# Query-block order 1, 2, 3, 0 across attention, output projection and FFN, with rescheduled Q/K projections and row-max transposes

A Trainium2 kernel in Tile, reviewed for correctness before it was run.

## The reference

~~~python
import numpy as np
import jax
import jax.numpy as jnp
def _softmax(x, axis=-1):
    return jax.nn.softmax(x, axis=axis)
def _gelu(x):
    return jax.nn.gelu(x, approximate=True)
def _silu(x):
    return jax.nn.silu(x)
def _sigmoid(x):
    return jax.nn.sigmoid(x)
def _layernorm(x, axis=-1, eps=1e-05):
    m = jnp.mean(x, axis=axis, keepdims=True)
    v = jnp.var(x, axis=axis, keepdims=True)
    return (x - m) / jnp.sqrt(v + eps)
def _scatter_add(tgt, idx, src, axis=0):
    return tgt.at[idx].add(src)
def _segment_sum(src, seg, n):
    return jax.ops.segment_sum(src, seg, n)
kernel_name = 'mk_prb_d1_jaxref_r4_515a58'
def setup_inputs(seed: int=0):
    np.random.seed(seed)
    _w = jnp.asarray
    def _L0_attn_setup():
        import jax, jax.numpy as jnp
        import numpy as np
        E2M1_GRID = jnp.array([0.0, 0.5, 1.0, 1.5, 2.0, 3.0, 4.0, 6.0], dtype=jnp.float32)
        E2M1_MIDS = (E2M1_GRID[1:] + E2M1_GRID[:-1]) / 2.0
        FP4_MAX = 6.0
        FP8_E4M3_MAX = 448.0
        def nvfp4_quant_dequant(w):
            O, I = w.shape
            w16 = w.reshape(O, I // 128, 8, 16)
            amax128 = jnp.max(jnp.abs(w16), axis=(-2, -1))
            outer = amax128 / (FP4_MAX * FP8_E4M3_MAX)
            outer = jnp.where(outer > 0, outer, 1.0)
            amax16 = jnp.max(jnp.abs(w16), axis=-1)
            inner = amax16 / FP4_MAX / outer[..., None]
            inner = inner.astype(jnp.float8_e4m3fn).astype(jnp.float32)
            scale = outer[..., None] * inner
            safe = jnp.where(scale > 0, scale, 1.0)[..., None]
            code = w16 / safe
            a = jnp.abs(code)
            idx = jnp.searchsorted(E2M1_MIDS, a)
            q = E2M1_GRID[idx] * jnp.sign(code)
            return (q * scale[..., None]).reshape(O, I)
        key = jax.random.key(seed)
        k0, k1, k2 = jax.random.split(key, 3)
        B, S, H = (2, 512, 512)
        hidden_states = jax.random.normal(k0, (B, S, H), dtype=jnp.float32)
        w_qkv = jax.random.normal(k1, (3 * H, H), dtype=jnp.float32) * 0.023
        w_o = jax.random.normal(k2, (H, H), dtype=jnp.float32) * 0.023
        w_qkv = nvfp4_quant_dequant(w_qkv)
        w_o = nvfp4_quant_dequant(w_o)
        return {'hidden_states': hidden_states, 'w_qkv': w_qkv, 'w_o': w_o}
    _L0_attn_in = _L0_attn_setup()
    def _L0_ffn_setup():
        import jax, jax.numpy as jnp
        import numpy as np
        BLOCK_SIZE = 32
        HIDDEN_SIZE = 512
        MLP_DIM = 4096
        NVFP4_LUT = jnp.array([0.0, 0.5, 1.0, 1.5, 2.0, 3.0, 4.0, 6.0, 0.0, -0.5, -1.0, -1.5, -2.0, -3.0, -4.0, -6.0], dtype=jnp.float32)
        def dequant_nvfp4(W_packed, scales, block=BLOCK_SIZE):
            N = W_packed.shape[0]
            low = W_packed & 15
            high = W_packed >> 4 & 15
            idx = jnp.stack([low, high], axis=-1).reshape(N, -1)
            vals = NVFP4_LUT[idx]
            K = vals.shape[1]
            vals = vals.reshape(N, K // block, block) * scales[:, :, None]
            return vals.reshape(N, K)
        key = jax.random.key(seed)
        ks = jax.random.split(key, 7)
        x = jax.random.normal(ks[0], (4, 32, HIDDEN_SIZE), dtype=jnp.float32)
        gate_W_packed = jax.random.randint(ks[1], (MLP_DIM, HIDDEN_SIZE // 2), 0, 64, dtype=jnp.int32)
        gate_scales = jax.random.uniform(ks[2], (MLP_DIM, HIDDEN_SIZE // BLOCK_SIZE), dtype=jnp.float32) * 0.1 + 0.001
        up_W_packed = jax.random.randint(ks[3], (MLP_DIM, HIDDEN_SIZE // 2), 0, 64, dtype=jnp.int32)
        up_scales = jax.random.uniform(ks[4], (MLP_DIM, HIDDEN_SIZE // BLOCK_SIZE), dtype=jnp.float32) * 0.1 + 0.001
        down_W_packed = jax.random.randint(ks[5], (HIDDEN_SIZE, MLP_DIM // 2), 0, 64, dtype=jnp.int32)
        down_scales = jax.random.uniform(ks[6], (HIDDEN_SIZE, MLP_DIM // BLOCK_SIZE), dtype=jnp.float32) * 0.1 + 0.001
        return {'x': x, 'gate_W_packed': gate_W_packed, 'gate_scales': gate_scales, 'up_W_packed': up_W_packed, 'up_scales': up_scales, 'down_W_packed': down_W_packed, 'down_scales': down_scales}
    _L0_ffn_in = _L0_ffn_setup()
    _d = {'L0_attn_hidden_states': _L0_attn_in['hidden_states'], 'L0_attn_w_qkv': _L0_attn_in['w_qkv'], 'L0_attn_w_o': _L0_attn_in['w_o'], 'L0_ffn_gate_W_packed': _L0_ffn_in['gate_W_packed'], 'L0_ffn_gate_scales': _L0_ffn_in['gate_scales'], 'L0_ffn_up_W_packed': _L0_ffn_in['up_W_packed'], 'L0_ffn_up_scales': _L0_ffn_in['up_scales'], 'L0_ffn_down_W_packed': _L0_ffn_in['down_W_packed'], 'L0_ffn_down_scales': _L0_ffn_in['down_scales']}
    _x0 = _d['L0_attn_hidden_states']
    _d['L0_attn_hidden_states'] = jax.random.normal(jax.random.fold_in(jax.random.key(seed), 1), (1, 2048, 512), dtype=_x0.dtype)
    del _x0
    return _d
def reference(L0_attn_hidden_states, L0_attn_w_qkv, L0_attn_w_o, L0_ffn_gate_W_packed, L0_ffn_gate_scales, L0_ffn_up_W_packed, L0_ffn_up_scales, L0_ffn_down_W_packed, L0_ffn_down_scales):
    def _L0_attn_ref(hidden_states, w_qkv, w_o):
        import jax, jax.numpy as jnp
        import numpy as np
        E2M1_GRID = jnp.array([0.0, 0.5, 1.0, 1.5, 2.0, 3.0, 4.0, 6.0], dtype=jnp.float32)
        E2M1_MIDS = (E2M1_GRID[1:] + E2M1_GRID[:-1]) / 2.0
        FP4_MAX = 6.0
        FP8_E4M3_MAX = 448.0
        def nvfp4_quant_dequant(w):
            O, I = w.shape
            w16 = w.reshape(O, I // 128, 8, 16)
            amax128 = jnp.max(jnp.abs(w16), axis=(-2, -1))
            outer = amax128 / (FP4_MAX * FP8_E4M3_MAX)
            outer = jnp.where(outer > 0, outer, 1.0)
            amax16 = jnp.max(jnp.abs(w16), axis=-1)
            inner = amax16 / FP4_MAX / outer[..., None]
            inner = inner.astype(jnp.float8_e4m3fn).astype(jnp.float32)
            scale = outer[..., None] * inner
            safe = jnp.where(scale > 0, scale, 1.0)[..., None]
            code = w16 / safe
            a = jnp.abs(code)
            idx = jnp.searchsorted(E2M1_MIDS, a)
            q = E2M1_GRID[idx] * jnp.sign(code)
            return (q * scale[..., None]).reshape(O, I)
        B, S, H = hidden_states.shape
        num_heads = 16
        head_dim = H // num_heads
        qkv = jnp.einsum('bsh,oh->bso', hidden_states, w_qkv)
        qkv = qkv.reshape(B, S, 3, num_heads, head_dim)
        qkv = jnp.transpose(qkv, (2, 0, 3, 1, 4))
        q, k, v = (qkv[0], qkv[1], qkv[2])
        scale = 1.0 / jnp.sqrt(jnp.float32(head_dim))
        scores = jnp.einsum('bhqd,bhkd->bhqk', q, k) * scale
        causal = jnp.tril(jnp.ones((S, S), dtype=bool))
        scores = jnp.where(causal, scores, jnp.finfo(scores.dtype).min)
        probs = jax.nn.softmax(scores, axis=-1)
        attn = jnp.einsum('bhqk,bhkd->bhqd', probs, v)
        attn = jnp.transpose(attn, (0, 2, 1, 3)).reshape(B, S, H)
        return jnp.einsum('bsh,oh->bso', attn, w_o)
    def _L0_ffn_ref(x, gate_W_packed, gate_scales, up_W_packed, up_scales, down_W_packed, down_scales):
        import jax, jax.numpy as jnp
        import numpy as np
        BLOCK_SIZE = 32
        HIDDEN_SIZE = 512
        MLP_DIM = 4096
        NVFP4_LUT = jnp.array([0.0, 0.5, 1.0, 1.5, 2.0, 3.0, 4.0, 6.0, 0.0, -0.5, -1.0, -1.5, -2.0, -3.0, -4.0, -6.0], dtype=jnp.float32)
        def dequant_nvfp4(W_packed, scales, block=BLOCK_SIZE):
            N = W_packed.shape[0]
            low = W_packed & 15
            high = W_packed >> 4 & 15
            idx = jnp.stack([low, high], axis=-1).reshape(N, -1)
            vals = NVFP4_LUT[idx]
            K = vals.shape[1]
            vals = vals.reshape(N, K // block, block) * scales[:, :, None]
            return vals.reshape(N, K)
        B, S, H = x.shape
        xt = x.reshape(B * S, H)
        Wg = dequant_nvfp4(gate_W_packed, gate_scales)
        Wu = dequant_nvfp4(up_W_packed, up_scales)
        Wd = dequant_nvfp4(down_W_packed, down_scales)
        gate = jnp.einsum('th,nh->tn', xt, Wg)
        up = jnp.einsum('th,nh->tn', xt, Wu)
        gelu = jnp.tanh(0.7978845608028654 * (gate + 0.044715 * gate ** 3)) * gate * 0.5 + gate * 0.5
        inter = gelu * up
        out = jnp.einsum('tn,hn->th', inter, Wd)
        return out.reshape(B, S, H)
    x = L0_attn_hidden_states
    xn = _layernorm(x, axis=-1)
    x = x + _L0_attn_ref(xn, L0_attn_w_qkv, L0_attn_w_o) + _L0_ffn_ref(xn, L0_ffn_gate_W_packed, L0_ffn_gate_scales, L0_ffn_up_W_packed, L0_ffn_up_scales, L0_ffn_down_W_packed, L0_ffn_down_scales)
    return x
_drawn_inputs = setup_inputs
def setup_inputs(seed=0):
    import zlib
    import numpy as np
    out = dict(_drawn_inputs(seed))
    spreads = {}
    factors = {'L0_attn_w_qkv': 8.0, 'L0_attn_w_o': 8.0}
    for name, (base, spread) in spreads.items():
        noise = np.random.default_rng([zlib.crc32(name.encode()), seed]).standard_normal(out[name].shape)
        drawn = base * np.exp(spread * noise) if base else spread * noise
        out[name] = jnp.asarray(drawn.astype(out[name].dtype))
    for name, factor in factors.items():
        out[name] = (out[name] * factor).astype(out[name].dtype)
    return out
~~~

## The kernel before

This version passed the check below.

~~~python
import math
from contextlib import ExitStack
import concourse.bass as bass
import concourse.tile as tile
from concourse import mybir
from concourse._compat import with_exitstack
from concourse.masks import make_causal_mask, make_identity
F16 = mybir.dt.float16
BF16 = mybir.dt.bfloat16
F32 = mybir.dt.float32
F32R = mybir.dt.float32r
I32 = mybir.dt.int32
AF = mybir.ActivationFunctionType
ALU = mybir.AluOpType
AX = mybir.AxisListType
PSUM = bass.MemoryType.PSUM
P = 128
S = 2048
H = 512
HEADS = 16
D = H // HEADS
NT = S // P
TB = 512
NTB = S // TB
NK = H // P
NOG = H // P
NP = HEADS // 2
FF = 4096
GN = 512
NG = FF // GN
NC = GN // P
EPS = 1e-5
MASKED = -3.0e38
SPLIT = 2.0**-12
HIGH = 0xFFFFF000 - (1 << 32)
TRUE = 2.0**14
HIGH_SCALE = (1.0 + SPLIT) * TRUE
MIXED_SCALE = -TRUE / SPLIT
STEPS = NTB * (NTB + 1) * 2
@with_exitstack
def block_kernel(
    ctx: ExitStack,
    tc: tile.TileContext,
    x: bass.AP,
    w_qk: bass.AP,
    w_v: bass.AP,
    w_o: bass.AP,
    packed: bass.AP,
    scales: bass.AP,
    out: bass.AP,
):
    nc = tc.nc
    const = ctx.enter_context(tc.tile_pool(name="const", bufs=1))
    ident = const.tile([P, P], F32, tag="ident", name="ident")
    make_identity(nc, ident)
    mask_qk = const.tile([P, TB], F32, tag="mask_qk", name="mask_qk")
    nc.vector.memset(mask_qk[:, : TB - P], 0.0)
    make_causal_mask(nc, mask_qk[:, TB - P :], mask_val=MASKED)
    ident_h = const.tile([P, P], BF16, tag="ident_h", name="ident_h")
    nc.vector.tensor_copy(ident_h, ident)
    ones_h = const.tile([P, P], BF16, tag="ones_h", name="ones_h")
    nc.vector.memset(ones_h, 1.0)
    ones = const.tile([P, D], F32, tag="ones", name="ones")
    nc.vector.memset(ones, 1.0)
    late = ctx.enter_context(tc.tile_pool(name="late", bufs=1, side="right"))
    aT = [
        [late.tile([P, TB], F32, tag=f"aT{og}_{b}", name=f"aT{og}_{b}") for b in range(NTB)]
        for og in range(NOG)
    ]
    norm_stack = ExitStack()
    norm = norm_stack.enter_context(tc.tile_pool(name="norm", bufs=1, side="right"))
    xnT = [norm.tile([P, NK, TB], F32, tag=f"xnT{b}", name=f"xnT{b}") for b in range(NTB)]
    with (
        tc.manual_schedule(),
        tc.tile_pool(name="small", bufs=4) as small,
        tc.tile_pool(name="wa", bufs=2) as wa,
        tc.tile_pool(name="vals", bufs=1) as vals,
        tc.tile_pool(name="qk", bufs=10) as qkp,
        tc.tile_pool(name="tops", bufs=6) as topsp,
        tc.tile_pool(name="neg", bufs=8) as negp,
        tc.tile_pool(name="probs", bufs=4) as probs,
        tc.tile_pool(name="sums", bufs=5) as sump,
        tc.tile_pool(name="clip", bufs=2) as clipp,
        tc.tile_pool(name="ps_s", bufs=3, space=PSUM) as ps_s,
        tc.tile_pool(name="ps_t", bufs=3, space=PSUM) as ps_t,
        tc.tile_pool(name="ps_m", bufs=1, space=PSUM) as ps_m,
    ):
        turn = [0]
        def spare(dtype, name):
            i = (turn[0] + 1) % 2
            return ps_m.tile([P, TB], dtype, tag=f"m{i}", name=name)
        v = [vals.tile([P, 4, H], F32, tag=f"v{b}", name=f"v{b}") for b in range(NTB)]
        parts = [vals.tile([P, 4, P], BF16, tag=f"parts{i}", name=f"parts{i}") for i in range(4)]
        for i in range(4):
            nc.gpsimd.memset(parts[i], 0.0)
        def load_qk(og):
            w = wa.tile([P, NK, 2, P], F32, tag="wqk", name=f"wqk{og}")
            nc.sync.dma_start(out=w, in_=w_qk[og].rearrange("p (k a o) -> p k a o", k=NK, a=2))
            return w
        qT, kT = {}, {}
        def project(og, b, which):
            for _ in project_halves(og, b, which):
                pass
        def project_halves(og, b, which):
            w = wqk[og]
            ps = spare(F32, f"ps_qk{og}_{b}_{which}")
            for k in range(NK):
                nc.tensor.matmul(
                    ps,
                    lhsT=w[:, k, which, :],
                    rhs=xnT[b][:, k, :],
                    start=(k == 0),
                    stop=(k == NK - 1),
                )
                if k == 1:
                    yield
            t = qkp.tile([P, TB], F32, tag=f"qk{which}", name=f"qk{which}_{og}_{b}")
            (qT, kT)[which][og, b] = t
            if which == 0:
                nc.scalar.activation(t, ps, AF.Copy, scale=1.0 / math.sqrt(D))
            else:
                nc.scalar.copy(t, ps)
            yield
        units, steps = [], []
        for qb in range(NTB):
            units += [(qb, i, c) for i in range(4) for c in range(qb)]
            units += [(qb, i, qb) for i in reversed(range(4))]
            steps += [(qb, kt) for kt in range(4 * qb + 4)]
        left = {(p, qb): 4 * (qb + 1) for p in range(NP) for qb in range(NTB)}
        tops, negs = {}, {}
        def rows_of(p, h):
            j = 2 * (p % 2) + h
            return slice(D * j, D * (j + 1))
        def tile_of(pool, name):
            return pool.tile([P, TB], F32, tag="s" if pool is ps_s else "t", name=name)
        def score_rows(p, n, pool):
            qb, i, c = units[n]
            w = TB if c < qb else (i + 1) * P
            tiles = []
            for h in range(2):
                rows = rows_of(p, h)
                ps = tile_of(pool, f"ps_s{p}_{n}_{h}")
                nc.tensor.matmul(
                    ps[:, :w],
                    lhsT=qT[p // 2, qb][rows, i * P : (i + 1) * P],
                    rhs=kT[p // 2, c][rows, :w],
                    start=True,
                    stop=True,
                )
                tiles.append(ps)
            return tiles
        def maxima(p, n, tiles):
            qb, i, c = units[n]
            if (p, qb) not in tops:
                tops[p, qb] = topsp.tile([P, 4, 2, NTB], F32, tag="tops", name=f"tops{p}_{qb}")
            w = TB if c < qb else (i + 1) * P
            for h, ps in enumerate(tiles):
                top = tops[p, qb][:, i, h, c : c + 1]
                if c == qb:
                    nc.vector.tensor_tensor_reduce(
                        ps[:, :w], ps[:, :w], mask_qk[:, TB - w :], 1.0, MASKED,
                        ALU.add, ALU.max, top,
                    )
                else:
                    nc.vector.tensor_reduce(top, ps[:, :w], AX.X, ALU.max)
            left[p, qb] -= 1
            if left[p, qb] == 0:
                split(p, qb)
        due, tick = [], [0]
        def split(p, qb):
            negm = negp.tile([P, 4, 2], F32, tag="negm", name=f"negm{p}_{qb}")
            nc.vector.tensor_reduce(
                negm, tops[p, qb][:, :, :, : qb + 1], AX.X, ALU.max, negate=True
            )
            buf = parts[2 * (p % 2) + qb % 2]
            part = buf.rearrange("p i (h w) -> p i h w", h=4)[:, :, 2 * (p % 2) : 2 * (p % 2) + 2]
            for j in range(3):
                nc.gpsimd.tensor_copy(part[:, :, :, j], negm)
                if j < 2:
                    nc.gpsimd.tensor_tensor(negm, negm, part[:, :, :, j], ALU.subtract)
            due.append((tick[0] + 4, p, qb, buf))
        def rows_from_parts():
            _, p, qb, buf = due.pop(0)
            og, half = p // 2, slice(64 * (p % 2), 64 * (p % 2 + 1))
            if p < 2:
                pt = ps_t.tile([P, TB], BF16, tag="t", name=f"pm{p}_{qb}")
            else:
                pt = spare(BF16, f"pm{p}_{qb}")
            for i in range(4):
                nc.tensor.transpose(pt[:, i * P : (i + 1) * P], buf[:, i, :], ident_h)
            if (og, qb) not in negs:
                negs[og, qb] = negp.tile([P, TB], BF16, tag="neg", name=f"neg{og}_{qb}")
            nc.scalar.copy(negs[og, qb][half], pt[half])
        def rows_when_due():
            if due and tick[0] >= due[0][0]:
                rows_from_parts()
            tick[0] += 1
        def score_cols(p, n, pool):
            qb, kt = steps[n]
            c0 = max(0, kt - 4 * qb) * P
            tiles = []
            for h in range(2):
                first = rows_of(p, h).start
                rows = slice(first, first + 3)
                ps = tile_of(pool, f"ps_t{p}_{n}_{h}")
                nc.tensor.matmul(
                    ps[:, c0:],
                    lhsT=ones_h[rows, :],
                    rhs=negs[p // 2, qb][rows, c0:],
                    start=True,
                    stop=False,
                )
                tiles.append(ps)
            return tiles
        def add_scores(p, n, tiles):
            qb, kt = steps[n]
            c0 = max(0, kt - 4 * qb) * P
            for h, ps in enumerate(tiles):
                rows = rows_of(p, h)
                nc.tensor.matmul(
                    ps[:, c0:],
                    lhsT=kT[p // 2, kt // 4][rows, (kt % 4) * P : (kt % 4 + 1) * P],
                    rhs=qT[p // 2, qb][rows, c0:],
                    start=False,
                    stop=True,
                )
        def exponentials(p, n, tiles):
            qb, kt = steps[n]
            c0 = max(0, kt - 4 * qb) * P
            prob = probs.tile([P, 2, TB], F32, tag="prob", name=f"prob{p}_{n}")
            if kt < 4 * qb:
                for h, ps in enumerate(tiles):
                    nc.scalar.activation(prob[:, h, :], ps, AF.Exp)
                return prob
            clip = clipp.tile([P, 2, P], F32, tag="clip", name=f"clip{p}_{n}")
            for h, ps in enumerate(tiles):
                nc.scalar.activation(clip[:, h], ps[:, c0 : c0 + P], AF.Relu, scale=-1.0)
                if c0 + P < TB:
                    nc.scalar.activation(prob[:, h, c0 + P :], ps[:, c0 + P :], AF.Exp)
            diag = prob[:, :, c0 : c0 + P]
            nc.scalar.activation(diag, clip, AF.Exp, scale=-1.0)
            nc.gpsimd.affine_select(
                out=diag,
                in_=diag,
                compare_op=ALU.is_ge,
                fill=0.0,
                base=0,
                pattern=[[0, 2], [1, P]],
                channel_multiplier=-1,
            )
            return prob
        avs, sums = {}, {}
        def attend(p, n, prob):
            qb, kt = steps[n]
            if kt == 0:
                turn[0] = (NTB * p + qb) % 2 if p < NP - 2 else p % 2
                avs[p, qb] = ps_m.tile([P, TB], F32, tag=f"m{turn[0]}", name=f"av{p}_{qb}")
            av = avs[p, qb]
            c0 = max(0, kt - 4 * qb) * P
            for h in range(4):
                head = 2 * p + h % 2
                nc.tensor.matmul(
                    av[D * h : D * (h + 1), c0:],
                    lhsT=v[kt // 4][:, kt % 4, D * head : D * (head + 1)] if h < 2 else ones,
                    rhs=prob[:, h % 2, c0:],
                    start=(kt == 0),
                    stop=(kt == 4 * qb + 3),
                )
            if kt == 4 * qb + 3:
                full.append((p, qb))
        full, invert = [], []
        def keep_attention():
            p, qb = full.pop(0)
            av = avs[p, qb]
            og, half = p // 2, slice(64 * (p % 2), 64 * (p % 2 + 1))
            if p % 2 == 0:
                sums[og, qb] = sump.tile([P, TB], F32, tag="sums", name=f"sums{og}_{qb}")
            nc.scalar.copy(aT[og][qb][half], av[:64])
            nc.vector.tensor_copy(sums[og, qb][half], av[64:])
            if p % 2 == 1:
                invert.extend((og, qb, i) for i in range(4))
        def normalize_attention():
            og, qb, i = invert.pop(0)
            part = sums[og, qb][:, i * P : (i + 1) * P]
            nc.vector.reciprocal(part, part)
            dst = aT[og][qb][:, i * P : (i + 1) * P]
            nc.gpsimd.tensor_tensor(dst, dst, part, ALU.mult)
        wqk = {0: None}
        with (
            tc.tile_pool(name="x", bufs=1) as xp,
            tc.tile_pool(name="xn", bufs=2) as xnp,
        ):
            xs = []
            for t in range(NT):
                xt = xp.tile([P, H], F32, tag=f"x{t % 8}", name=f"x{t}")
                nc.sync.dma_start(out=xt, in_=x[t * P : (t + 1) * P, :])
                xs.append(xt)
                if t == 3:
                    wqk[0] = load_qk(0)
                    wv = xp.tile([P, NK, H], F32, tag="wv", name="wv")
                    nc.sync.dma_start(out=wv, in_=w_v.rearrange("p (k o) -> p k o", k=NK))
            wqk[1] = load_qk(1)
            mvs, rstds = {}, {}
            def statistics(b, first=0, n=4):
                key = f"{b}_{first}"
                mv = small.tile([P, n, 2], F32, tag="mv", name=f"mv{key}")
                for i in range(n):
                    st = small.tile([P, 6], F32, tag="st", name=f"st{key}_{i}")
                    nc.vector.bn_stats(st, xs[4 * b + first + i])
                    nc.vector.bn_aggr(mv[:, i, :], st)
                ve = small.tile([P, n], F32, tag="ve", name=f"ve{key}")
                nc.vector.tensor_scalar(ve, mv[:, :, 1], EPS, None, ALU.add)
                sd = small.tile([P, n], F32, tag="sd", name=f"sd{key}")
                nc.scalar.activation(sd, ve, AF.Sqrt)
                q = small.tile([P, n], F32, tag="q", name=f"q{key}")
                nc.vector.reciprocal(q, sd)
                nc.vector.tensor_tensor(q, q, ve, ALU.mult)
                nc.vector.tensor_tensor(q, q, sd, ALU.add)
                nc.vector.tensor_scalar(q, q, 0.5, None, ALU.mult)
                rstd = small.tile([P, n], F32, tag="rstd", name=f"rstd{key}")
                nc.vector.reciprocal(rstd, q)
                for i in range(n):
                    mvs[b, first + i], rstds[b, first + i] = mv[:, i, 0:1], rstd[:, i : i + 1]
            xns = {}
            def normalize(b, i):
                xn = xnp.tile([P, NK, 8, 16], F32, tag="xn", name=f"xn{b}_{i}")
                nc.vector.tensor_scalar(
                    xn,
                    xs[4 * b + i].rearrange("p (b r k) -> p k r b", b=16, r=8),
                    mvs[b, i],
                    rstds[b, i],
                    ALU.subtract,
                    ALU.mult,
                )
                xns[b, i] = xn
            def flip(b, i):
                bank = i % 2 if b == 0 else b < 3
                pt = ps_m.tile([P, TB], F32, tag=f"m{int(bank)}", name=f"ptx{b}_{i}")
                xn = xns.pop((b, i))
                for k in range(NK):
                    nc.tensor.transpose(
                        pt[:, k * P : (k + 1) * P], xn[:, k].rearrange("p r b -> p (r b)"), ident
                    )
                nc.scalar.copy(
                    xnT[b][:, :, i * P : (i + 1) * P],
                    pt.rearrange("p (k t) -> p k t", k=NK),
                )
            def value_halves(t):
                ps = ps_m.tile([P, H], F32, tag="m0", name=f"ps_v{t}")
                for k in range(NK):
                    nc.tensor.matmul(
                        ps,
                        lhsT=xnT[t // 4][:, k, (t % 4) * P : (t % 4 + 1) * P],
                        rhs=wv[:, k, :],
                        start=(k == 0),
                        stop=(k == NK - 1),
                    )
                    if k == 1:
                        yield
                nc.scalar.copy(v[t // 4][:, t % 4, :], ps)
                yield
            for i in range(4):
                if i % 2 == 0:
                    statistics(0, i, 2)
                normalize(0, i)
                flip(0, i)
            later = [(1, b, which) for b in range(NTB) for which in range(2)]
            n = 0
            for b in range(NTB):
                if b + 1 < NTB:
                    statistics(b + 1)
                    normalize(b + 1, 0)
                project(0, b, 0)
                project(0, b, 1)
                for i in range(4):
                    if b + 1 < NTB:
                        flip(b + 1, i)
                    full_width = [value_halves(4 * b + i)] * 2
                    if b >= 2:
                        full_width += [project_halves(*later.pop(0))] * 2
                    for j in range(b + 1):
                        rows_when_due()
                        tiles = [score_rows(0, n, ps_s), score_rows(1, n, ps_t)]
                        for p in range(2):
                            maxima(p, n, tiles[p])
                        if j == 0 and i < 3 and b + 1 < NTB:
                            normalize(b + 1, i + 1)
                        n += 1
                        for _ in range(-(-len(full_width) // (b + 1 - j))):
                            next(full_width.pop(0))
        places = (70, 72, 74, 76, 9, 10, 18, 20)
        pending, waiting = [], False
        for m in range((NP - 2) * STEPS):
            p, n = divmod(m, STEPS)
            ahead = p + 3 if p % 2 == 0 else p + 1
            og, own = p // 2, m % (2 * STEPS)
            rows_when_due()
            ps = score_cols(p, n, ps_t)
            ps_max = score_rows(ahead, n, ps_s)
            add_scores(p, n, ps)
            if len(pending) == 2:
                attend(*pending.pop(0))
            prob = exponentials(p, n, ps)
            maxima(ahead, n, ps_max)
            if waiting:
                keep_attention()
            waiting = bool(full)
            pending.append((p, n, prob))
            qb, kt = steps[n]
            if invert and kt < 4 * qb:
                normalize_attention()
            if own in places:
                i = places.index(own)
                ahead_og = og + 2 if i < 4 else og + 1
                if (i < 4 or og > 0) and ahead_og < NOG:
                    project(ahead_og, i // 2, i % 2)
            if og + 2 < NOG and own == 20:
                wqk[og + 2] = load_qk(og + 2)
        while due:
            rows_from_parts()
        for n in range(STEPS):
            two = [score_cols(NP - 2, n, ps_t), score_cols(NP - 1, n, ps_s)]
            for i in range(2):
                add_scores(NP - 2 + i, n, two[i])
            for _ in range(2):
                attend(*pending.pop(0))
            for i in range(2):
                pending.append((NP - 2 + i, n, exponentials(NP - 2 + i, n, two[i])))
            while full:
                keep_attention()
            if invert:
                normalize_attention()
        while pending:
            attend(*pending.pop(0))
        while full:
            keep_attention()
        while invert:
            normalize_attention()
    lmp = ctx.enter_context(tc.tile_pool(name="lm", bufs=1, reuse_waits="tile"))
    accp = ctx.enter_context(tc.tile_pool(name="acc", bufs=1, reuse_waits="tile"))
    wdp = ctx.enter_context(tc.tile_pool(name="wd", bufs=2, reuse_waits="tile"))
    stage = ctx.enter_context(tc.tile_pool(name="stage", bufs=3, reuse_waits="tile"))
    tp = ctx.enter_context(tc.tile_pool(name="deq", bufs=2, reuse_waits="tile"))
    gup = ctx.enter_context(tc.tile_pool(name="gu", bufs=4, reuse_waits="tile"))
    ps_f = ctx.enter_context(tc.tile_pool(name="ps_f", bufs=8, space=PSUM))
    def bank(name):
        return ps_f.tile([P, TB], F32, tag="f", name=name)
    W = 2 * P
    def load_words(g, m, j):
        words = packed[g].rearrange("p (m c n) -> p m c n", m=3, c=2)[:, m]
        scale = scales[g].rearrange("b (m n) -> b m n", m=3)[:, m]
        pk = stage.tile([P, W], I32, tag="pk", name=f"pk{g}_{m}_{j}")
        if m < 2:
            cols = slice(j * P, (j + 1) * P)
            nc.sync.dma_start(out=pk.rearrange("p (c n) -> p c n", c=2), in_=words[:, :, cols])
        else:
            cols = slice((j % 2) * W, (j % 2 + 1) * W)
            nc.sync.dma_start(out=pk, in_=words[:, j // 2, cols])
        n = cols.stop - cols.start
        sc = stage.tile([P, W], F32, tag="sc", name=f"sc{g}_{m}_{j}")
        for r in range(8):
            nc.sync.dma_start(out=sc[16 * r : 16 * (r + 1), :n], in_=scale[:, cols])
        return pk, sc
    gu, wd = {}, {}
    def piece(g, m, j, staged):
        key = f"{g}_{m}_{j}"
        pk, sc = staged
        code = tp.tile([P, W], I32, tag="code", name=f"code{key}")
        nc.vector.tensor_scalar(code, pk, 0xFF, None, ALU.bitwise_and)
        yield 0.29
        spread = tp.tile([P, W], I32, tag="spread", name=f"spread{key}")
        nc.vector.scalar_tensor_tensor(
            spread, code, 12, code, ALU.logical_shift_left, ALU.bitwise_or
        )
        yield 0.43
        y = tp.tile([P, W], I32, tag="code", name=f"y{key}")
        nc.vector.tensor_scalar(
            y, spread, 9, 0x0E000E00, ALU.logical_shift_left, ALU.bitwise_and
        )
        yield 0.29
        nc.vector.tensor_scalar(
            spread, spread, 12, 0x80008000 - (1 << 32), ALU.logical_shift_left, ALU.bitwise_and
        )
        yield 0.29
        mag = tp.tile([P, W], I32, tag="mag", name=f"mag{key}")
        mag16 = mag.bitcast(F16)
        nc.vector.tensor_tensor(mag, y, spread, ALU.bitwise_or)
        if m == 2:
            cols = slice((j % 2) * W, (j % 2 + 1) * W)
            for nib in range(2):
                c = 2 * (j // 2) + nib
                if (g, c) not in wd:
                    wd[g, c] = wdp.tile([P, H], F32, tag=f"wd{nib}", name=f"wd{g}_{c}")
                codes = mag16.rearrange("p (n nib) -> p nib n", nib=2)[:, nib]
                nc.gpsimd.tensor_tensor(wd[g, c][:, cols], codes, sc, ALU.mult)
            yield 0.43
            return
        w = tp.tile([P, NK, P], F32, tag="w", name=f"w{key}")
        for c in range(2):
            nc.gpsimd.tensor_tensor(
                w[:, 2 * c : 2 * c + 2],
                mag16.rearrange("p (c n nib) -> p c nib n", c=2, nib=2)[:, c],
                sc[:, :P].unsqueeze(1).to_broadcast([P, 2, P]),
                ALU.mult,
            )
        yield 0.43
        yield None
        parts = gup.tile([P, 3, NK, P], F32R, tag="gu", name=f"gu{key}")
        high = tp.tile([P, NK, P], F32, tag="high", name=f"high{key}")
        nc.vector.tensor_scalar(high.bitcast(I32), w.bitcast(I32), HIGH, None, ALU.bitwise_and)
        nc.gpsimd.tensor_tensor(parts[:, 1], w, high, ALU.subtract)
        nc.scalar.activation(parts[:, 2], high, AF.Copy, scale=SPLIT)
        nc.scalar.copy(parts[:, 0], high)
        nc.gpsimd.tensor_tensor(
            parts[:, 2], parts[:, 2].bitcast(F32), parts[:, 1].bitcast(F32), ALU.subtract
        )
        gu[g, m, j] = parts
        yield 0.43
    pieces = [(0, 0, 0), (0, 1, 0), (0, 2, 0)]
    for g in range(NG):
        for j in range(0, NC, 2):
            pieces += [(g, 0, j + 1), (g, 1, j + 1), (g, 2, j + 1)]
            h, i = (g, j + 2) if j + 2 < NC else (g + 1, 0)
            if h < NG:
                pieces += [(h, 0, i), (h, 1, i), (h, 2, i)]
    staged = []
    def fetch():
        if pieces:
            staged.append((pieces[0], load_words(*pieces.pop(0))))
    def weights():
        rest, made = None, 0
        while True:
            if made < limit[0]:
                key, words = staged.pop(0)
                ops = piece(*key, words)
                for i, cost in enumerate(ops):
                    if cost is None:
                        break
                    yield cost
                    if i == 3 and rest is not None:
                        yield from rest
                        rest = None
                fetch()
                made += 1
                if key[1] < 2:
                    rest = ops
            else:
                if rest is not None:
                    yield from rest
                    rest = None
                yield None
    work = weights()
    budget, limit = [0.0], [3]
    def advance(us):
        budget[0] = min(budget[0] + us, us + 0.3)
        while budget[0] > 0:
            cost = next(work)
            if cost is None:
                return
            budget[0] -= cost
    def need(made):
        while not made():
            assert next(work) is not None
    lm = [lmp.tile([P, 2, NK, TB], F32R, tag=f"lm{b}", name=f"lm{b}") for b in range(NTB)]
    xh = {}
    def end(rest):
        if rest is not None:
            for _ in rest:
                pass
    def token_rest(b, k):
        x, low, mixed = xnT[b][:, k], lm[b][:, 0, k], lm[b][:, 1, k]
        high = tp.tile([P, TB], F32, tag="high", name=f"highx{b}_{k}")
        nc.vector.tensor_scalar(high.bitcast(I32), x.bitcast(I32), HIGH, None, ALU.bitwise_and)
        nc.gpsimd.tensor_tensor(low, x, high, ALU.subtract)
        yield
        nc.vector.scalar_tensor_tensor(
            mixed, high, SPLIT, low.bitcast(F32), ALU.mult, ALU.subtract
        )
        nc.scalar.activation(low, low.bitcast(F32), AF.Copy, scale=1.0 / SPLIT)
    def token_high(b, k):
        xh[b, k] = late.tile([P, TB], F32R, tag=f"aT{k}_{b}", name=f"xh{b}_{k}")
        nc.vector.scalar_tensor_tensor(
            xh[b, k], lm[b][:, 0, k].bitcast(F32), -SPLIT, xnT[b][:, k], ALU.mult, ALU.add
        )
    with tc.manual_schedule():
        wo = []
        for og in range(0, NOG, 2):
            t = gup.tile([P, 3, NK, P], F32, tag="gu", name=f"wo{og}")
            for i in range(2):
                wo.append(t[:, i].rearrange("p k o -> p (k o)"))
                nc.sync.dma_start(out=wo[og + i], in_=w_o[og + i])
        acc = [accp.tile([P, H], F32, tag=f"acc{t}", name=f"acc{t}") for t in range(NT)]
        for t in range(NT):
            nc.sync.dma_start(out=acc[t], in_=x[t * P : (t + 1) * P, :])
            if t in (1, 2, 3):
                fetch()
        tokens = None
        for t in range(NT):
            po = bank(f"po{t}")
            for og in range(NOG):
                nc.tensor.matmul(
                    po,
                    lhsT=aT[og][t // 4][:, (t % 4) * P : (t % 4 + 1) * P],
                    rhs=wo[og],
                    start=(og == 0),
                    stop=(og == NOG - 1),
                )
            nc.vector.tensor_tensor(acc[t], acc[t], po, ALU.add)
            end(tokens)
            tokens = token_rest(t // 4, t % 4)
            next(tokens)
            if t >= 4:
                token_high(t // 4 - 1, t % 4)
            if t >= 3:
                advance(0.9)
        need(lambda: (0, 0, 0) in gu and (0, 1, 0) in gu)
        end(tokens)
        for k in range(NK):
            token_high(NTB - 1, k)
        norm_stack.close()
        ip = ctx.enter_context(
            tc.tile_pool(name="inter", bufs=10, side="right", reuse_waits="tile")
        )
        ep = ctx.enter_context(tc.tile_pool(name="elem", bufs=2, side="right", reuse_waits="tile"))
        def combine(ps, dst, name):
            t = ep.tile([P, TB], F32, tag="t", name=f"t{name}")
            nc.scalar.activation(t, ps[0], AF.Copy, scale=HIGH_SCALE)
            nc.vector.scalar_tensor_tensor(dst, ps[1], MIXED_SCALE, t, ALU.mult, ALU.add)
        def products(g, m, j, b):
            ps = [bank(f"gu{g}_{m}_{j}_{b}_{i}") for i in range(2)]
            parts = gu[g, m, j]
            for k in range(NK):
                for dst, i, mov, start, stop in (
                    (ps[0], 0, xh[b, k], k == 0, False),
                    (ps[0], 1, lm[b][:, 0, k], False, k == NK - 1),
                    (ps[1], 2, lm[b][:, 1, k], k == 0, k == NK - 1),
                ):
                    nc.tensor.matmul(dst, lhsT=parts[:, i, k], rhs=mov, start=start, stop=stop)
            return ps
        inters = {}
        def gate_and_up(g, j, b):
            name = f"{g}_{j}_{b}"
            need(lambda: (g, 0, j) in gu and (g, 1, j) in gu)
            ps = products(g, 0, j, b)
            down()
            gate = ep.tile([P, TB], F32, tag="gate", name=f"gate{name}")
            combine(ps, gate, f"g{name}")
            nc.scalar.activation(gate, gate, AF.Gelu_apprx_tanh)
            advance(0.5)
            add()
            ps = products(g, 1, j, b)
            down()
            advance(0.8)
            inter = ip.tile([P, TB], F32, tag="inter", name=f"inter{name}")
            combine(ps, inter, f"u{name}")
            nc.vector.tensor_tensor(inter, gate, inter, ALU.mult)
            inters[g, j, b] = inter
            if j % 2 == 1:
                downs.extend((g, j, 4 * b + i) for i in range(4))
            add()
            advance(1.4)
        downs, adds = [], []
        def down():
            if not downs:
                return
            g, j, t = downs.pop(0)
            po = bank(f"pd{g}_{j}_{t}")
            for c in (j - 1, j):
                nc.tensor.matmul(
                    po,
                    lhsT=inters[g, c, t // 4][:, (t % 4) * P : (t % 4 + 1) * P],
                    rhs=wd[g, c],
                    start=(c == j - 1),
                    stop=(c == j),
                )
            adds.append((g, j, t, po))
        def add():
            if not adds:
                return
            g, j, t, po = adds.pop(0)
            nc.vector.scalar_tensor_tensor(acc[t], po, TRUE, acc[t], ALU.mult, ALU.add)
            if (g, j) == (NG - 1, NC - 1):
                nc.sync.dma_start(out=out[t * P : (t + 1) * P, :], in_=acc[t])
        for g in range(NG):
            for j in range(NC):
                for b in range(NTB):
                    limit[0] = min(3 * (NC * g + j + 2), 3 * NC * NG)
                    gate_and_up(g, j, b)
        while downs:
            down()
            add()
def _arranged(a):
    import numpy as np
    x = np.asarray(a["L0_attn_hidden_states"]).reshape(S, H)
    w = np.asarray(a["L0_attn_w_qkv"])
    w_qk = w[: 2 * H].reshape(2, NOG, P, 16, 8, 4)
    w_qk = w_qk.transpose(1, 4, 3, 5, 0, 2).reshape(NOG, P, NK * 2 * P)
    w_v = w[2 * H :].reshape(H, 16, 8, 4).transpose(2, 1, 3, 0).reshape(P, NK * H)
    w_o = np.asarray(a["L0_attn_w_o"]).T.reshape(NOG, P, H)
    def wide(w):
        w = np.asarray(w).reshape(NG, 16, 8, 4, 16, 8, 2)
        return w.transpose(0, 5, 4, 6, 3, 2, 1).reshape(NG, P, 2 * GN)
    def wide_scales(s):
        return np.asarray(s).reshape(NG, 16, 8, 4, 16).transpose(0, 4, 3, 2, 1).reshape(NG, 16, GN)
    wd = np.asarray(a["L0_ffn_down_W_packed"]).reshape(H, NG, 16, 8, 2)
    wd = wd.transpose(1, 3, 2, 4, 0).reshape(NG, P, 2 * H)
    sd = np.asarray(a["L0_ffn_down_scales"]).reshape(H, NG, 16).transpose(1, 2, 0)
    packed = np.concatenate(
        [wide(a["L0_ffn_gate_W_packed"]), wide(a["L0_ffn_up_W_packed"]), wd], axis=2
    )
    scales = np.concatenate(
        [wide_scales(a["L0_ffn_gate_scales"]), wide_scales(a["L0_ffn_up_scales"]), sd], axis=2
    )
    named = {
        "x": x, "w_qk": w_qk, "w_v": w_v, "w_o": w_o, "packed": packed, "scales": scales
    }
    return {n: np.ascontiguousarray(v) for n, v in named.items()}
def kernel(**inputs):
    import concourse.bacc as bacc
    from concourse.bass_utils import run_bass_kernel_spmd
    arrays = _arranged(inputs)
    nc = bacc.Bacc("TRN2", target_bir_lowering=False, num_devices=1, dynamic_dma_scratch_size=1024)
    args = [
        nc.dram_tensor(n, v.shape, mybir.dt.from_np(v.dtype), kind="ExternalInput").ap()
        for n, v in arrays.items()
    ]
    out = nc.dram_tensor("out", (S, H), F32, kind="ExternalOutput").ap()
    with tile.TileContext(nc) as tc:
        block_kernel(tc, *args, out)
    r = run_bass_kernel_spmd(nc, [arrays], core_ids=[0])
    return r.results[0]["out"].reshape(1, S, H)
~~~

## The change

The change visits the query blocks as `ORDER = (1, 2, 3, 0)` instead of 0 to 3, so that each head pair ends on its shortest block. The maxima units, the attention steps, the output projection, the token splitting and the FFN all follow that order. The Q and K projections move to new steps, so each tile is ready just before its first use. The flush of pending row maxima before the last two head pairs is replaced by the usual delayed handling inside their loop.

~~~diff
--- before.py
+++ after.py
@@ -35,8 +35,9 @@
 HIGH = 0xFFFFF000 - (1 << 32)
 TRUE = 2.0**14
 HIGH_SCALE = (1.0 + SPLIT) * TRUE
 MIXED_SCALE = -TRUE / SPLIT
+ORDER = (1, 2, 3, 0)
 STEPS = NTB * (NTB + 1) * 2
 @with_exitstack
 def block_kernel(
     ctx: ExitStack,
@@ -120,10 +121,11 @@
                 nc.scalar.activation(t, ps, AF.Copy, scale=1.0 / math.sqrt(D))
             else:
                 nc.scalar.copy(t, ps)
             yield
-        units, steps = [], []
-        for qb in range(NTB):
+        units, steps, first = [], [], {}
+        for qb in ORDER:
+            first[qb] = len(units)
             units += [(qb, i, c) for i in range(4) for c in range(qb)]
             units += [(qb, i, qb) for i in reversed(range(4))]
             steps += [(qb, kt) for kt in range(4 * qb + 4)]
         left = {(p, qb): 4 * (qb + 1) for p in range(NP) for qb in range(NTB)}
@@ -364,10 +366,10 @@
                     statistics(0, i, 2)
                 normalize(0, i)
                 flip(0, i)
             later = [(1, b, which) for b in range(NTB) for which in range(2)]
-            n = 0
             for b in range(NTB):
+                n = first[b]
                 if b + 1 < NTB:
                     statistics(b + 1)
                     normalize(b + 1, 0)
                 project(0, b, 0)
@@ -387,9 +389,10 @@
                             normalize(b + 1, i + 1)
                         n += 1
                         for _ in range(-(-len(full_width) // (b + 1 - j))):
                             next(full_width.pop(0))
-        places = (70, 72, 74, 76, 9, 10, 18, 20)
+        places = {66: (0, 1), 68: (1, 1), 70: (1, 0)}
+        places_own = {5: (2, 1), 6: (2, 0), 14: (3, 1), 16: (3, 0), 26: (0, 0)}
         pending, waiting = [], False
         for m in range((NP - 2) * STEPS):
             p, n = divmod(m, STEPS)
             ahead = p + 3 if p % 2 == 0 else p + 1
@@ -408,18 +411,16 @@
             pending.append((p, n, prob))
             qb, kt = steps[n]
             if invert and kt < 4 * qb:
                 normalize_attention()
-            if own in places:
-                i = places.index(own)
-                ahead_og = og + 2 if i < 4 else og + 1
-                if (i < 4 or og > 0) and ahead_og < NOG:
-                    project(ahead_og, i // 2, i % 2)
+            if own in places and og + 2 < NOG:
+                project(og + 2, *places[own])
+            if own in places_own and og > 0 and og + 1 < NOG:
+                project(og + 1, *places_own[own])
             if og + 2 < NOG and own == 20:
                 wqk[og + 2] = load_qk(og + 2)
-        while due:
-            rows_from_parts()
         for n in range(STEPS):
+            rows_when_due()
             two = [score_cols(NP - 2, n, ps_t), score_cols(NP - 1, n, ps_s)]
             for i in range(2):
                 add_scores(NP - 2 + i, n, two[i])
             for _ in range(2):
@@ -589,14 +590,15 @@
             for i in range(2):
                 wo.append(t[:, i].rearrange("p k o -> p (k o)"))
                 nc.sync.dma_start(out=wo[og + i], in_=w_o[og + i])
         acc = [accp.tile([P, H], F32, tag=f"acc{t}", name=f"acc{t}") for t in range(NT)]
-        for t in range(NT):
+        order = [4 * b + i for b in ORDER for i in range(4)]
+        for n, t in enumerate(order):
             nc.sync.dma_start(out=acc[t], in_=x[t * P : (t + 1) * P, :])
-            if t in (1, 2, 3):
+            if n in (1, 2, 3):
                 fetch()
         tokens = None
-        for t in range(NT):
+        for n, t in enumerate(order):
             po = bank(f"po{t}")
             for og in range(NOG):
                 nc.tensor.matmul(
                     po,
@@ -608,16 +610,16 @@
             nc.vector.tensor_tensor(acc[t], acc[t], po, ALU.add)
             end(tokens)
             tokens = token_rest(t // 4, t % 4)
             next(tokens)
-            if t >= 4:
-                token_high(t // 4 - 1, t % 4)
-            if t >= 3:
+            if n >= 4:
+                token_high(ORDER[n // 4 - 1], n % 4)
+            if n >= 3:
                 advance(0.9)
         need(lambda: (0, 0, 0) in gu and (0, 1, 0) in gu)
         end(tokens)
         for k in range(NK):
-            token_high(NTB - 1, k)
+            token_high(ORDER[-1], k)
         norm_stack.close()
         ip = ctx.enter_context(
             tc.tile_pool(name="inter", bufs=10, side="right", reuse_waits="tile")
         )
@@ -682,9 +684,9 @@
             if (g, j) == (NG - 1, NC - 1):
                 nc.sync.dma_start(out=out[t * P : (t + 1) * P, :], in_=acc[t])
         for g in range(NG):
             for j in range(NC):
-                for b in range(NTB):
+                for b in ORDER:
                     limit[0] = min(3 * (NC * g + j + 2), 3 * NC * NG)
                     gate_and_up(g, j, b)
         while downs:
             down()
~~~

## The check

The check is the build for the chip, then a run in the instruction-level simulator with its race detector on. The run must end, and the outputs must be finite and agree with the reference within bounds. The ways it can end:

A. it passes
B. a data race: two accesses to the same memory (SBUF, PSUM or DRAM) that nothing orders, a PSUM bank conflict among them
C. a semaphore race: a wait that different increments can meet, or an increment or clear that is not ordered with a wait and can change what the wait sees
D. deadlock or hang: instructions wait on each other for ever, whether the build finds the cycle, the simulator stops, or the run times out
E. NaN or inf turns up in an output or on the way
F. wrong values: finite, but they differ from the reference by more than the check allows
G. a read of memory that was never written or still holds another tile's data, or an access out of bounds
H. the build refuses the kernel: no space, an operand or instruction that the hardware rules do not allow, or a check of the builder such as low-precision accumulation
I. the chip stops the program with an error

## The review, before the run

**Unit indexing.** `first` is {1: 0, 2: 8, 3: 20, 0: 36}. The prologue still walks b = 0..3 and consumes 4(b+1) units from `first[b]`, which matches `units`. The `first` inside `score_cols` and `statistics` is local. Safe.

**Q/K production against use.**
- Block 1 of the next group needs q1 and k0 at n=0 and k1 at n=4. They are made at own = 70, 66 and 68 of the previous group.
- q2 is needed at n=8 (made at 6) and k2 at 16 (made at 5).
- q3 is needed at 20 (made at 16) and k3 at 32 (made at 14).
- q0 is needed at 36 (made at 26).
- `load_qk` at own 20 precedes 66.
- Slots peak at 9 for `qk1` and 8 for `qk0`, against `bufs=10`. Safe.

**parts, negs, tops, sums.** Block parity runs 1, 0, 1, 0, so `parts[2 * (p % 2) + qb % 2]` still alternates, and each buffer is transposed before it is refilled. `negs` holds at most two groups of four in 8 slots. `sums` stays within 5, even though no normalization runs during block 0 in the main loop.

**PSUM banks m0/m1, main loop.** `turn[0] = (NTB * p + qb) % 2` still alternates 1, 0, 1, 0. A row transpose runs five steps after its `split`: n = 12, 24, 40 and 44. The previous `av` is evacuated at n = 10, 22, 38 and 42. The projections at own 5, 6, 14, 16, 26, 66, 68 and 70 also fall after the evacuation. Safe.

**PSUM banks m0/m1, last loop.** This is the place that deserves the least trust. The old code emptied `due` before this loop; now `rows_when_due()` runs inside it.
- Pair 6 is scanned during p=5. Its block 3 splits at m=235 and is popped at tail n=0. There `turn` is 0, so `spare` gives m1, and (5,3) left m1 at m=238. That one is fine.
- Pair 6, block 0 splits at m=239. `due.append((tick[0] + 4, ...))` runs after that step's tick increment. With 40 prologue calls the tick is 280 and the entry is due at 284, which is tail n=4.
- At tail n=1, `attend` starts both accumulators with `p % 2`: `av6_1` in m0 and `av7_1` in m1. `turn[0]` is left at 1.
- At n=4, `spare` computes i = (1+1)%2 = 0 and asks for m0. `av6_1` has received kt 0..2 by then. Its kt 3..7 come at n=4..8, and `keep_attention` runs at n=8.
- `ps_m` has `bufs=1` per tag, and m1 is equally occupied. All eight banks are taken (3+3+2), so no spare bank exists from n=1 to n=8.

The four transposes into `pm6_0` therefore need a slot whose release depends on matmuls and evacuation copies written later. Under `tc.manual_schedule()` the TensorE instructions appear to keep written order. The hand-placed delays such as `tick[0] + 4` make sense only in that case. The transposes wait for `av6_1` to be released, and the matmuls that would finish `av6_1` sit behind them on the same engine. That is a slot cycle, which the build should report.

The one escape is a schedule that lets the later `attend` matmuls pass the transposes. They do not depend on `pm6_0`, and its result is not needed until n=36.

**Output projection and tokens.** `token_high(ORDER[n // 4 - 1], n % 4)` reuses tag `aT{k}_{b}` only after all four `po` groups of that block. `end(tokens)` completes the block's last low part first. The final call uses `ORDER[-1]`. `fetch` and `advance` keep their counts. Safe.

**FFN.** The b order changes only dictionary keys and the sequence; `inters`, `downs` and `acc[t]` stay consistent. Safe.

**Numerics.** The arithmetic for each block is unchanged. The trn2 rule that a group's first matmul clears the written-bits of its bank and quadrants (PSUM page of the Trainium skill) is respected, since no two live groups are meant to share a bank and quadrant.

Chances: A 11%, B 1%, C 1%, D 79%, E 1%, F 2%, G 3%, H 2%, I 0%.

Forecast: D.

## The result

The version deadlocked.

~~~text
DeadlockException: Deadlock detected!
Tile pm6_0_6957 (needed by I-6958, InstMatmult from kernel.py::192) is waiting for a slot of tag 'm0' of pool 'ps_m' (bufs=1); all of that tag's slots are held by av6_1_6883.
If the tiles on a line above must be live at the same time, raise bufs= for their tag or give some of them another tag.
  line 730, in kernel: with tile.TileContext(nc) as tc:
~~~

## The repair

A later version passed the same check. Against the failing version:

~~~diff
--- before.py
+++ after.py
@@ -181,10 +181,10 @@
                 if j < 2:
                     nc.gpsimd.tensor_tensor(negm, negm, part[:, :, :, j], ALU.subtract)
             due.append((tick[0] + 4, p, qb, buf))
-        def rows_from_parts():
+        def rows_from_parts(joint):
             _, p, qb, buf = due.pop(0)
             og, half = p // 2, slice(64 * (p % 2), 64 * (p % 2 + 1))
-            if p < 2:
+            if p < 2 or joint:
                 pt = ps_t.tile([P, TB], BF16, tag="t", name=f"pm{p}_{qb}")
             else:
                 pt = spare(BF16, f"pm{p}_{qb}")
@@ -193,9 +193,9 @@
             if (og, qb) not in negs:
                 negs[og, qb] = negp.tile([P, TB], BF16, tag="neg", name=f"neg{og}_{qb}")
             nc.scalar.copy(negs[og, qb][half], pt[half])
-        def rows_when_due():
+        def rows_when_due(joint=False):
             if due and tick[0] >= due[0][0]:
-                rows_from_parts()
+                rows_from_parts(joint)
             tick[0] += 1
         def score_cols(p, n, pool):
             qb, kt = steps[n]
@@ -419,7 +419,7 @@
             if og + 2 < NOG and own == 20:
                 wqk[og + 2] = load_qk(og + 2)
         for n in range(STEPS):
-            rows_when_due()
+            rows_when_due(joint=True)
             two = [score_cols(NP - 2, n, ps_t), score_cols(NP - 1, n, ps_s)]
             for i in range(2):
                 add_scores(NP - 2 + i, n, two[i])
~~~

## Which parts matter

Each of these was run through the same check:

- the repair without its part at lines 422 to 422 (from `rows_when_due()`) of the failing version: deadlocked, as before

## Why

The fault is the replacement of the flush before the last loop. The old code ran `while due:` / `rows_from_parts()` before `for n in range(STEPS):`. The new code calls `rows_when_due()` inside that loop. From n = 1 to n = 8 there both `ps_m` slots hold accumulators, whereas at the main loop's calls of `spare` at most one does.

**When the late entry comes due.**
- `STEPS` is 40, and the prologue calls `rows_when_due()` 4·(1+2+3+4) = 40 times.
- At m = 239 the main loop's call leaves the tick at 280. In the same step `maxima` for pair 6 finishes block 0, the last in `ORDER`.
- `due.append((tick[0] + 4, p, qb, buf))` therefore stores 284. In the last loop the test at trip n sees tick 280 + n, so the entry is popped at n = 4.

**Code order in the last loop.**
1. At n = 1 `attend` starts pair 6, block 1. `turn[0]` is `p % 2` = 0, so `av6_1` takes tag `m0`. Pair 7 then takes `m1` and leaves `turn[0]` at 1.
2. The trips n = 1, 2 and 3 give `av6_1` its kt 0, 1 and 2.
3. At n = 4, before that trip's `attend`, `rows_from_parts` runs. p is 6, so it calls `spare`, which computes (1 + 1) % 2 = 0 and asks for `m0` for `pm6_0`.
4. The matmuls for kt 3 to 7 come later, at n = 4 to 8. The copies of `keep_attention`, which release `av6_1`, come at n = 8.

So the holder `av6_1` comes first, the waiter `pm6_0` next, and the holder's release last. The transposes wait for the release. The matmuls needed for that release stand behind them on TensorE, under `tc.manual_schedule()`. The tool names this waiter and holder. By the numbering of the repair's hunks, line 192 is `nc.tensor.transpose(...)`.

`spare` assumes that the tag other than `turn[0]` is free. That holds at the main loop's calls, with one pair in flight, and fails with two.

**The repair.** The decisive pair is `rows_when_due(joint=True)` in the last loop and `if p < 2 or joint:`, which puts the tile in `ps_t`, tag `t`. The last users of those three slots there are score tiles, whose `exponentials` are already written. The release of `pm6_0` is the scalar copy written directly after its transposes. No wait of this tile then points at later code, so this is a cure and does not just silence the check. The result is first needed at n = 36, where block 0 of pair 6 starts.

The run without the call-site edit deadlocked as before, so the flag must be passed. The new signatures and the forwarding of `joint` are plumbing. `if p < 2 or joint:` was not removed alone (not run); by the code the flag would then do nothing. The flag also moves `pm6_3`, popped at n = 0, although `m1` was free then.

By reading, `ORDER` is not what closes the cycle. With the old order and the same loop, pair 6's last split also falls at m = 239 and pops at n = 4, before block 0's accumulator is evacuated (not run). Restoring the flush under the new order should also avoid the cycle, since `m1` is free at that point (not run).

The message prints one waiter and its holder, not the whole cycle. The TensorE-order link is read from the code.

## On a chip

The build stops, so no program from this version reaches a chip. If the same order were issued with its wait, it would hang: the Trainium skill's page "TensorE: Matmul & The Clock Gate" says matmuls start and complete in program order, so the transposes would block the matmuls that must finish before their bank is freed. Without the wait, the bf16 transposes would overwrite live partial sums, because the skill's page "PSUM — Partial Sum Buffer" says such transposes never accumulate.

## The review in hindsight

The review was right, and named the same tile, tag and holder as the tool. The deciding step was to treat the moved call as a new context for `spare`. It computed the due tick (280 + 4, so n = 4) and read `turn[0]` as 1 after both `attend` calls of n = 1. It then found that "`spare` computes i = (1+1)%2 = 0 and asks for m0", with five of the eight `kt` steps of `av6_1` still to be written.

It also cleared the entry popped at n = 0 separately and did not condemn the whole loop.

One statement is too broad: "so no spare bank exists from n=1 to n=8". All eight banks are reserved by the pools, but tag `t` of `ps_t` keeps rotating. Its slots are released by `exponentials` already written, and the repair puts the tile there. This did not affect the verdict.

## What to carry to other kernels

When a helper picks a "free" slot from a toggle, check it in every loop that calls it. A rule that holds with one accumulator in flight can fail when a second takes the other slot. When a flush before a loop becomes a delayed call inside it, work out the trip on which the last entry comes due, and list who holds each single-buffered tag there. If the holder's remaining matmuls are written after the waiter on the same engine under `tc.manual_schedule()`, and its evacuation depends on them, the slot wait closes a cycle and the build should report a deadlock. Look for a tag whose earlier users are released by code already written, and check as well what the new tile's own release waits on.
